# A change to a kernel

A Trainium2 kernel in raw Bass for eight cores. Each change is traced through the code before it is run; then its result is given, and at the end why.

## The inputs

From the reference program:

~~~python
kernel_name = 'mk_recurrent_d1_jaxref_2048_3e6a37'
~~~

The reference program's inputs, by name, type and shape, before any split over the cores:

~~~text
L0_attn_x: float32 [8, 2048, 2048]
L0_attn_Wq: float32 [2048, 4096]
L0_attn_Wk: float32 [2048, 1024]
L0_attn_Wv: float32 [2048, 512]
L0_attn_Wo: float32 [2048, 2048]
L0_attn_lq1: float32 [16, 128]
L0_attn_lq2: float32 [16, 128]
L0_attn_lk1: float32 [16, 128]
L0_attn_lk2: float32 [16, 128]
L0_attn_rms_w: float32 [128]
L0_ffn_w_up: float32 [4096, 2048]
L0_ffn_w_down: float32 [2048, 4096]
~~~

## The kernel

This version passes the check below. Parts that the changes do not touch are left out, as marked.

~~~python
import itertools
import numpy as np
import ml_dtypes
import concourse.bass as bass
import concourse.mybir as mybir
from concourse.bass_utils import run_bass_kernel_spmd
from concourse.alu_op_type import AluOpType as AO
from contextlib import ExitStack
F32 = mybir.dt.float32
BF16 = mybir.dt.bfloat16
I8 = mybir.dt.int8
W8 = mybir.dt.float8e4
AF = mybir.ActivationFunctionType
AX = mybir.AxisListType.X
T = 2048
E = 2048
H = 16
KVH = 4
NEG = -1e34
LAM = 0.8 - 0.6 * float(np.exp(-0.3 * 0))
CR = 1.0 - LAM
IFF = 4096
NE = E // 128
# ... lines 24 to 30 stand in the diff
    ang = th[:, None] * np.arange(T, dtype=np.float64)[None, :]
    cos, sin = np.cos(ang), np.sin(ang)
    tri = np.where(np.arange(128)[None, :] > np.arange(128)[:, None],
                   NEG, 0.0).astype(ml_dtypes.bfloat16)
    ii, jj = np.meshgrid(np.arange(128), np.arange(128), indexing="ij")
    v = (ii & jj).astype(np.int64)
    par = np.zeros((128, 128), dtype=np.int64)
    while v.max() > 0:
        par ^= (v & 1)
        v >>= 1
    h128 = np.where(par == 0, 1.0, -1.0)
    return {"cos": cos.astype(np.float32), "sin": sin.astype(np.float32), "tri": tri,
            "h128b": h128.astype(ml_dtypes.bfloat16),
            "nh128b": (-h128).astype(ml_dtypes.bfloat16),
# ... lines 45 to 60 left out
        self.sem, self.n = sem, 0
# ... lines 62 to 65 left out
def build_program():
    nc = bass.Bass("TRN2", target_bir_lowering=False)
    dt = lambda n, sh, ty, kind: nc.dram_tensor(n, sh, ty, kind=kind).ap()
    x = dt("x", [T, E], F32, "ExternalInput")
# ... lines 70 to 76 left out
    cosd = dt("cosd", [128, T], F32, "ExternalInput")
    sind = dt("sind", [128, T], F32, "ExternalInput")
# ... lines 79 to 89 left out
    out = dt("out", [T, E], F32, "ExternalOutput")
    xq_h = dt("xq_h", [128, NE * T], BF16, "Internal")
    qk_h = dt("qk_h", [20, 128, 2, T], BF16, "Internal")
    xnT_h = dt("xnT_h", [128, NE * T], BF16, "Internal")
    attT_h = dt("attT_h", [128, H * T], BF16, "Internal")
    s_h = dt("s_h", [T, E], BF16, "Internal")
    wu8_h = dt("wu8_h", [128, 32, 16, 128], W8, "Internal")
    wd8_h = dt("wd8_h", [128, 4, 32, 512], W8, "Internal")
    with ExitStack() as st:
        sbuf = lambda n, sh, ty: st.enter_context(nc.sbuf_tensor(n, sh, ty))
        sem = lambda n: st.enter_context(nc.semaphore(n))
# ... lines 101 to 109 left out
        tri_s = sbuf("tri_s", [128, 128], BF16)
# ... lines 111 to 113 left out
        idn_s = sbuf("idn_s", [128, 128], BF16)
# ... lines 115 to 118 left out
        epsidn_s = sbuf("epsidn_s", [128, 128], F32)
# ... lines 120 to 122 left out
        with ExitStack() as pa:
            with ExitStack() as px:
                xn = px.enter_context(nc.sbuf_tensor("xn", [128, 16, T], BF16, side="right"))
# ... lines 126 to 132 left out
def _lambda(nc, sem, dve, g):
    loaded, mul, mm, ex, sub, rep = (sem("l_" + n) for n in
                                     ("ld", "mul", "mm", "ex", "sub", "rep"))
    with ExitStack() as ph:
        sb = lambda n, sh: ph.enter_context(nc.sbuf_tensor(n, sh, F32))
        pt = lambda n: ph.enter_context(nc.psum_tensor(n, [128, 512], F32))
        l = [sb(f"lam_l{i}", [128, 16]) for i in range(4)]
        row1, row2, lamrow = sb("row1", [1, 16]), sb("row2", [1, 16]), sb("lamrow", [1, 16])
        p0, p1, p2 = pt("p0"), pt("p1"), pt("p2")
        loads = [(g["tri_s"], g["trid"]), (g["h128b_s"], g["h128bd"]),
                 (g["h128f_s"], g["h128fd"]), (g["idn_s"], g["idnd"]),
                 (g["onr"], g["ones_rd"]), (g["onc"], g["ones_cd"]),
                 (g["rms_s"], g["rmswd"]), (g["eps1_s"], g["eps1d"]),
                 (g["ones_s"], g["onesd"]), (g["epsidn_s"], g["epsidnd"]),
                 (g["idf_s"], g["idfd"]), (g["nh128b_s"], g["nh128bd"])] + list(zip(l, g["lqk"]))
        with nc.Block() as blk:
            @blk.sync
            def _(e):
# ... lines 151 to 153 left out
            def _(e):
# ... lines 155 to 157 left out
                e.wait_ge(ex, 1)
                dve(e, e.tensor_sub(lamrow[:, :], row1[:, :], row2[:, :]))
                e.tensor_scalar(lamrow[:, :], lamrow[:, :], float(LAM), -1.0, AO.add,
                                AO.mult).then_inc(sub, 1)
            @blk.tensor
            def _(e):
# ... lines 164 to 172 left out
            def _(e):
                e.wait_ge(mm, 1)
                e.activation(row1[:, :], p0[0:1, 0:16], AF.Exp)
                e.activation(row2[:, :], p1[0:1, 0:16], AF.Exp).then_inc(ex, 1)
                e.wait_ge(mm, 2)
                e.copy(out=g["neglam"][:, :], in_=p2[:, 0:16]).then_inc(rep, 1)
def _front(nc, sem, dve, xn, g):
    ld = [sem(f"n_ld{i}") for i in range(3)]
    var, sdv, ngd, xnd, tp, xe = (sem("n_" + n) for n in ("var", "sd", "ng", "xn", "tp", "xe"))
    mm, ev, bf, mxd, mt, dgd, rep, qd, cvd = (
        sem("h_" + n) for n in ("mm", "ev", "bf", "mx", "mt", "dg", "rep", "q", "cv"))
    qst = [sem(f"h_qst{i}") for i in range(2)]
    wl = [sem(f"w_ld{i}") for i in range(3)]
    red, col, wmm, rt, wrep = (sem("w_" + n) for n in ("red", "col", "mm", "rt", "rep"))
# ... lines 187 to 189 left out
    with ExitStack() as ph:
        sb = lambda n, sh, ty=F32: ph.enter_context(nc.sbuf_tensor(n, sh, ty))
        two = lambda n, sh, ty=F32: [sb(f"{n}{i}", sh, ty) for i in range(2)]
        pt = lambda n, sh, ty=F32: ph.enter_context(nc.psum_tensor(n, sh, ty))
        xt = [sb(f"xt{i}", [128, 2048]) for i in range(3)]
        bst, mv, sd, rstd, negmr = (two(n, [128, k]) for n, k in
                                    (("bst", 24), ("mv", 2), ("sd", 1), ("rstd", 1), ("negmr", 1)))
# ... lines 197 to 199 left out
        diag = mx
# ... lines 201 to 205 left out
        psT = [pt(f"psNT{i}", [128, 8, 128], BF16) for i in range(2)]
        psH = [pt(f"psNH{i}", [128, 512]) for i in range(4)]
        psX, psR = pt("psNX", [128, 512]), pt("psNR", [128, 512])
        with nc.Block() as blk:
            @blk.gpsimd
            def _(e):
# ... lines 212 to 218 left out
            def _(e):
# ... lines 220 to 239 left out
            def _(e):
                def turn(c):
                    for t in range(4 * c, 4 * c + 4):
                        e.wait_ge(xnd, t + 1)
                        for i in range(2):
                            n = 2 * t + i
                            if n >= 2:
                                e.wait_ge(xe, n - 1)
                            for j in range(8):
                                op = e.transpose(psT[n % 2][:, j, :],
                                                 xnb[t % 2][:, (8 * i + j) * 128:(8 * i + j + 1) * 128],
                                                 g["idn_s"][:, :])
                            op.then_inc(tp, 1)
# ... lines 253 to 264 left out
                def scale(c):
# ... lines 266 to 273 left out
                    e.matmul(psR[:, :], g["ones_s"][:, :], diag[:, :], start=True,
                             stop=True).then_inc(rep, 1)
                turn(0)
                turn(1)
                for c in range(4):
                    hadamard(c)
                    if c + 2 < 4:
                        turn(c + 2)
                    scale(c)
                for k in range(2):
                    e.wait_ge(col, k + 1)
# ... lines 285 to 294 left out
            def _(e):
                def evacuate(t):
                    for i in range(2):
                        e.wait_ge(tp, 2 * t + i + 1)
                        e.copy(out=xn[:, 8 * i:8 * i + 8, t * 128:(t + 1) * 128],
                               in_=psT[i][:, :, :]).then_inc(xe, 1)
                def normalise(c):
                    for t in range(4 * c, 4 * c + 4):
                        p = t % 2
                        e.wait_ge(var, t + 1)
                        e.activation(sd[p][:, :], mv[p][:, 1:2], AF.Sqrt,
                                     bias=g["eps1_s"][:, :]).then_inc(sdv, 1)
                        e.wait_ge(ngd, t + 1)
                        if t >= 2:
                            e.wait_ge(tp, 2 * (t - 1))
                        e.activation(xnb[p][:, :], xt[t % 3][:, :], AF.Identity,
                                     bias=negmr[p][:, :], scale=rstd[p][:, :]).then_inc(xnd, 1)
                        if t % 4:
                            evacuate(t - 1)
                    evacuate(4 * c + 3)
                def half(c):
# ... lines 316 to 330 left out
                half(0)
                for c in range(4):
                    if c + 2 < 4:
                        normalise(c + 2)
                    if c + 1 < 4:
                        half(c + 1)
                    widen(c)
                for k, src in enumerate((psH[2], psH[3], psX)):
# ... lines 339 to 341 left out
            def _(e):
                jobs = iter(range(64))
                def magnitudes(n):
                    for j in itertools.islice(jobs, n):
# ... lines 346 to 348 left out
                def statistics(c):
                    for t in range(4 * c, 4 * c + 5):
# ... lines 351 to 360 left out
                        if t > 4 * c:
# ... lines 362 to 365 left out
                            dve(e, e.reciprocal(rstd[p][:, :], sd[p][:, :]))
                            e.scalar_tensor_tensor(negmr[p][:, :], mv[p][:, 0:1], -1.0, rstd[p][:, :],
                                                   AO.mult, AO.mult).then_inc(ngd, 1)
                            magnitudes(2)
                def last_stage(c):
                    Wc = W[c % 2]
                    for k in range(8):
# ... lines 373 to 377 left out
                        op = e.tensor_tensor(Wc[:, k, :], Wc[:, k, :], psH[n % 4][:, :], AO.add)
# ... lines 379 to 387 left out
                def quantise(c):
# ... lines 389 to 396 left out
                    for i in range(4):
                        op = e.tensor_scalar(diag[:, i * 128:(i + 1) * 128], g["idf_s"][:, :],
                                             rm1[:, i:i + 1], 127.0, AO.mult, AO.mult)
# ... lines 400 to 404 left out
                    for q in range(4):
                        op = e.tensor_tensor(qi[:, 4 * q:4 * q + 4, :], W[c % 2][:, 4 * q:4 * q + 4, :],
                                             psR[:, :].unsqueeze(1).broadcast_to([128, 4, 512]), AO.mult)
# ... lines 408 to 418 left out
                for k in range(2):
                    e.reduce_sum(cols[k][:, :], acc[:, 32 * k:32 * k + 32], axis=AX).then_inc(col, 1)
                for k in range(2):
                    e.wait_ge(wmm, k + 1)
                    dve(e, e.tensor_scalar(ws[k][:, :], psH[k][0:1, 0:1], 1.0 / NW_ELEM, 1e-5,
                                           AO.mult, AO.max))
# ... lines 425 to 429 left out
def _project(nc, sem, dve, xn, vg, g):
    pj, fa, fb, rope, vm, ve, vl, tab, td, tc8 = (
        sem("p_" + n) for n in ("pj", "fa", "fb", "rope", "vm", "ve", "vl", "tab", "td", "tc"))
    ul, tl, ts = ([sem(f"p_{n}{i}") for i in range(4)] for n in ("ul", "tl", "ts"))
    st, xst = [sem(f"p_st{i}") for i in range(2)], sem("p_xst")
    qk_h, wqk, wv, xnT_h = g["qk_h"], g["wqk"], g["wv"], g["xnT_h"]
    rws, wu8, wd8 = (g["rwsu"], g["rwsd"]), g["wu8_h"], g["wd8_h"]
    with ExitStack() as ph:
        sb = lambda n, sh, ty=F32: ph.enter_context(nc.sbuf_tensor(n, sh, ty))
        wu = [sb(f"wu{i}", [128, 16, 256], BF16) for i in range(4)]
        wvs = sb("wvs", [128, 16, 512], BF16)
        cosT, sinT = sb("cosT", [128, T]), sb("sinT", [128, T])
        r1, r2, r3, r4 = ([sb(f"r{k}{i}", [128, 512]) for i in range(2)] for k in range(1, 5))
        qk = [sb(f"qk{i}", [128, 2, T], BF16) for i in range(2)]
# ... lines 444 to 446 left out
        pt = lambda n: ph.enter_context(nc.psum_tensor(n, [128, 512], F32))
        psP = [[pt(f"psP{i}{k}") for k in range(2)] for i in range(3)]
        psV = [pt(f"psV{i}") for i in range(2)]
        UNITS = [5 * gr + i for gr in range(KVH) for i in range(5) if i == 0 or 4 * gr + i - 1 < H1]
        NU, NP, NJ = len(UNITS), 4 * len(UNITS), 128
        SLOTS = [("p", p) for p in range(8)] + [("v", i) for i in range(8)] + \
            [("p", p) for p in range(8, NP)]
        def due(j):
            return 1 + j * (len(SLOTS) - 3) // NJ
# ... lines 456 to 463 left out
        with nc.Block() as blk:
            @blk.sync
            def _(e):
# ... lines 467 to 479 left out
                for j in range(NJ):
                    if j in (16, 32, 48, 64):
                        c = slice(4 * (j // 16 - 1), 4 * (j // 16))
                        e.dma_start(out=xnT_h.rearrange("p (f t) -> p f t", f=16)[:, c, :],
# ... lines 484 to 493 left out
            def _(e):
                def load(u):
                    if u >= 4:
                        e.wait_ge(pj, 8 * (u - 3))
                    for q in range(4):
                        e.dma_start(out=wu[u % 4][:, 4 * q:4 * q + 4, :],
# ... lines 500 to 515 left out
            def _(e):
                def project(p):
                    u, c = p // 4, p % 4
                    if c == 0:
                        e.wait_ge(ul[u % 4], 64 * (u // 4 + 1))
                    for part, free in enumerate((fa, fb)):
                        if p >= 3:
                            e.wait_ge(free, p - 2)
                        for k in range(16):
                            op = e.matmul(psP[p % 3][part][:, :], wu[u % 4][:, k, part * 128:(part + 1) * 128],
                                          xn[:, k, c * 512:(c + 1) * 512], start=(k == 0), stop=(k == 15))
                        op.then_inc(pj, 1)
# ... lines 528 to 536 left out
                for kind, i in SLOTS:
                    if kind == "p":
                        project(i)
# ... lines 540 to 543 left out
            def _(e):
                def ternary(j):
# ... lines 546 to 548 left out
                    e.activation(w8i[j % 4][:, :], w32[j % 4][:, :], AF.Copy,
                                 scale=rws[j // 64][:, :]).then_inc(td, 1)
                j = 0
                for s, (kind, i) in enumerate(SLOTS):
# ... lines 553 to 556 left out
                    while j < NJ and due(j) <= s:
# ... lines 558 to 560 left out
            def _(e):
                def rotate(p):
                    u, c, b = p // 4, p % 4, p % 2
                    (A, B), sl = psP[p % 3], slice(c * 512, (c + 1) * 512)
                    e.wait_ge(pj, 2 * p + 1)
                    e.tensor_tensor(r1[b][:, :], A[:, :], cosT[:, sl], AO.mult)
                    e.tensor_tensor(r3[b][:, :], A[:, :], sinT[:, sl], AO.mult).then_inc(fa, 1)
                    e.wait_ge(pj, 2 * p + 2)
                    e.tensor_tensor(r2[b][:, :], B[:, :], sinT[:, sl], AO.mult)
                    e.tensor_tensor(r4[b][:, :], B[:, :], cosT[:, sl], AO.mult).then_inc(fb, 1)
                    if c == 0 and u >= 2:
                        e.wait_ge(st[u % 2], 16 * (u // 2))
                    e.wait_ge(fb, p + 1)
                    e.tensor_tensor(qk[u % 2][:, 0, sl], r1[b][:, :], r2[b][:, :], AO.subtract)
                    e.tensor_tensor(qk[u % 2][:, 1, sl], r3[b][:, :], r4[b][:, :], AO.add).then_inc(rope, 1)
                def clip(j):
# ... lines 577 to 579 left out
                    to, src = w8t[j % 4][:, :], w8i[j % 4][:, :]
                    if j < 64:
                        to = to.rearrange("p (o k c) -> p k o c", o=2, k=4)
                        src = src.rearrange("p (k o c) -> p k o c", k=4, o=2)
                    e.tensor_scalar(to, src, 1.0, -1.0, AO.min, AO.max, saturate=False).then_inc(tc8, 1)
                e.wait_ge(tab, 32)
                j = 0
                for s, (kind, i) in enumerate(SLOTS):
                    if kind == "p":
                        if i >= 2:
                            e.wait_ge(rope, i - 1)
                        rotate(i)
                    while j < NJ and due(j) <= s - 1:
                        clip(j)
                        j += 1
# ... lines 595 to 623 stand in the diff
        cs = [sb(f"cs{i}", [128, 2, 512]) for i in range(2)]
# ... lines 625 to 633 stand in the diff
            pieces.append([(b, min(8, qt + 1 - b)) for b in range(0, qt + 1, 8)])
            first.append(first[-1] + len(pieces[t]))
# ... lines 636 to 648 stand in the diff
                    if h % 4 == 0:
                        if h >= 8:
                            e.wait_ge(en[1], first[16 * (h - 4)])
                        unit(kg[h // 4 % 2], 5 * (h // 4), kvl[h // 4 % 2])
                    if h >= 2:
                        e.wait_ge(en[1], first[16 * (h - 1)])
                    if h >= H1:
                        for i in range(2):
                            e.wait_ge(sd[i], 16 * 2 * (h - H1 + 1))
                    unit(qh[h % 2], row(h), ql[h % 2])
                def tables(p):
                    c = p % 4
                    if p >= 2:
                        e.wait_ge(rope, p - 1)
                    for k, src in enumerate((cosd, sind)):
                        e.dma_start(out=cs[p % 2][:, k, :],
                                    in_=src[:, c * 512:(c + 1) * 512]).then_inc(cl[p % 2], 16)
                def store(p):
                    e.wait_ge(rope, p + 1)
                    c = p % 4
                    e.dma_start(out=qk_h[row(H1 + p // 4)][:, :, c * 512:(c + 1) * 512],
                                in_=qs[p % 2][:, :, :]).then_inc(sd[p % 2], 16)
                def tokens(p):
                    if p >= 2:
                        e.wait_ge(pj, 2 * (p - 1))
                    for q in range(4):
                        e.dma_start(out=xa[p % 2][:, 4 * q:4 * q + 4, :],
                                    in_=xnT_h.rearrange("p (f t) -> p f t", f=16)[
                                        :, 4 * q:4 * q + 4, p % 4 * 512:p % 4 * 512 + 512]
                                    ).then_inc(xl[p % 2], 16)
                head(0)
                for p in range(2):
                    tokens(p)
                    tables(p)
# ... lines 683 to 689 stand in the diff
                        tokens(p + 2)
                    store(p)
                    if p + 2 < NP:
                        tables(p + 2)
                for h in range(h, 16):
                    head(h)
            @blk.tensor
            def _(e):
                def project(p, part, k):
# ... lines 699 to 795 stand in the diff
                    ks, r = (t % 16 + 1) * 128, t % 4
# ... lines 797 to 835 stand in the diff
                        e.wait_ge(sd[p % 2], 16 * (p // 2))
                    dve(e, e.tensor_tensor(qs[p % 2][:, 0, :], r1[:, :], r2[:, :], AO.subtract))
                    e.tensor_tensor(r1[:, :], B[:, :], cos, AO.mult).then_inc(fb, 1)
                    e.wait_ge(fb, p + 1)
                    e.tensor_tensor(qs[p % 2][:, 1, :], r3[:, :], r1[:, :], AO.add).then_inc(rope, 1)
# ... lines 841 to 847 stand in the diff
                    if len(pieces[t]) == 2:
                        dve(e, e.tensor_add(Zs[:, two], z, Za[:, four + 2:four + 4]))
                        z = Zs[:, two]
                    dve(e, e.reciprocal(R[:, two], z))
                    dve(e, e.scalar_tensor_tensor(cf[:, one], R[:, 2 * r + 1:2 * r + 2],
                                                  g["neglam"][:, h:h + 1], z[:, 0:1],
                                                  AO.mult, AO.mult))
                    dve(e, e.tensor_scalar(e1[:, 0:ks], e1[:, 0:ks], cf[:, one], None, AO.mult))
                    e.wait_ge(dg, t + 1)
                    e.tensor_add(e0[:, 0:ks], e0[:, 0:ks], e1[:, 0:ks]).then_inc(dif, 1)
                def evacuate(t):
                    m, q = t // 4, t % 4
                    for i, (b, nb) in enumerate(pieces[t]):
                        n = first[t] + i
                        e.wait_ge(tp, n + 1)
# ... lines 863 to 869 stand in the diff
                        e.wait_ge(sqd, m)
                        e.wait_ge(atd, m)
                    e.tensor_copy(araw[:, :], psAt[:, :]).then_inc(ar, 1)
                def normed(m):
                    e.wait_ge(rsd, m + 1)
                    e.wait_ge(ar, m + 1)
                    if m >= 2:
                        e.wait_ge(ast[m % 2], 16 * (m // 2))
# ... lines 878 to 895 stand in the diff
                    if i >= 3:
                        e.wait_ge(pj, 8 * (i - 2))
                    for q in range(4):
                        e.dma_start(out=wu[i % 3][:, 4 * q:4 * q + 4, :],
                                    in_=wqk[row(H1 + i), :, 4 * q:4 * q + 4, :]).then_inc(ul[i % 3], 16)
                def diagonal(t):
                    qt = t % 16
# ... lines 903 to 921 stand in the diff
                                in_=att[m % 2][:, :]).then_inc(ast[m % 2], 16)
                for i in range(3):
                    unit_load(i)
# ... lines 925 to 938 stand in the diff
    mm, ev = sem("o_mm"), sem("o_ev")
    wl, al = ([sem(f"o_{n}{i}") for i in range(4)] for n in ("wl", "al"))
    sto = [sem(f"o_st{i}") for i in range(4)]
    wo, s_h, attT_h = g["wo"], g["s_h"], g["attT_h"]
    with ExitStack() as ph:
        sb = lambda n, sh: ph.enter_context(nc.sbuf_tensor(n, sh, BF16))
        wos = [sb(f"wos{i}", [128, 16, 512]) for i in range(4)]
        atc = [sb(f"atc{i}", [128, 16, 512]) for i in range(4)]
        sstg = [sb(f"sstg{i}", [128, 512]) for i in range(4)]
        psS = [ph.enter_context(nc.psum_tensor(f"psS{i}", [128, 512], F32)) for i in range(4)]
        with nc.Block() as blk:
            @blk.gpsimd
            def _(e):
# ... lines 952 to 957 left out
            def _(e):
# ... lines 959 to 972 left out
            def _(e):
# ... lines 974 to 979 left out
            def _(e):
# ... lines 981 to 992 left out
def _ffn(nc, sem, dve, g):
    xl, rl, sq, mm, hm, ev, qd, cv = (sem("f_" + n) for n in
                                      ("xl", "rl", "sq", "mm", "hm", "ev", "q", "cv"))
    mxd, mt, dgd, rep, bet = (sem("f_" + n) for n in ("mx", "mt", "dg", "rep", "bet"))
# ... lines 997 to 1002 left out
    with ExitStack() as ph:
        sb = lambda n, sh, ty=F32: ph.enter_context(nc.sbuf_tensor(n, sh, ty))
        pt = lambda n, sh, ty=F32: ph.enter_context(nc.psum_tensor(n, sh, ty))
# ... lines 1006 to 1013 left out
        mx, diag = sb("fmx", [128, 512]), sb("fdiag", [128, 512])
# ... lines 1015 to 1020 left out
        psU = [pt(f"psU{i}", [128, 512]) for i in range(2)]
        psH = [pt(f"psHf{i}", [128, 512]) for i in range(2)]
        psD = [pt(f"psD{i}", [128, 512]) for i in range(4)]
# ... lines 1024 to 1035 left out
        with nc.Block() as blk:
            @blk.sync
            def _(e):
# ... lines 1039 to 1043 left out
                def up_first(c):
                    if c:
                        e.wait_ge(mm, NG * c)
                    for q in range(4):
                        e.dma_start(out=xq[:, 4 * q:4 * q + 4, :],
                                    in_=xq_h.rearrange("p (f t) -> p f t", f=16)[
                                        :, 4 * q:4 * q + 4, c * 512:(c + 1) * 512]).then_inc(xl, 16)
# ... lines 1051 to 1105 left out
            def _(e):
# ... lines 1107 to 1115 left out
                def up(c):
                    e.wait_ge(xl, 64 * (c + 1))
                    for o in range(NG):
# ... lines 1119 to 1132 left out
                        elif o:
# ... lines 1134 to 1142 left out
                def spread_scale(c):
                    e.wait_ge(dgd, c + 1)
                    e.wait_ge(ev, NG * (c + 1))
                    e.matmul(psR[c][:, :], g["ones_s"][:, :], diag[:, :], start=True,
# ... lines 1147 to 1175 left out
            def _(e):
# ... lines 1177 to 1188 left out
                def up(c):
                    for o in range(NG):
# ... lines 1191 to 1208 left out
                        first = 18 if c == 1 else 1
                        if c and first <= o < first + 8:
                            if c == 1 and o == first:
                                e.wait_ge(hm, NG + 16)
                            convert(c - 1, o - first)
                    leave(NG * c + NG - 1)
                def gate(c):
                    for m in range(16 * c, 16 * c + 16):
# ... lines 1217 to 1222 left out
                        e.activation(gb[m % 2][:, :], psD[i][:, :], AF.Silu,
                                     scale=beta[c % 2][:, i:i + 1]).then_inc(sg, 1)
# ... lines 1225 to 1232 left out
            def _(e):
                def inner(r, by):
                    a, t = W[:, 4 * r:4 * r + 4, :], W[:, 4 * by:4 * by + 4, :]
                    pa_, pt_ = (v.rearrange("p (i two) c -> p i two c", two=2) for v in (a, t))
                    e.tensor_tensor(pt_[:, :, 0, :], pa_[:, :, 0, :], pa_[:, :, 1, :], AO.add)
                    dve(e, e.tensor_tensor(pt_[:, :, 1, :], pa_[:, :, 0, :], pa_[:, :, 1, :],
                                           AO.subtract))
                    e.tensor_tensor(a[:, 0:2, :], t[:, 0:2, :], t[:, 2:4, :], AO.add)
                    dve(e, e.tensor_tensor(a[:, 2:4, :], t[:, 0:2, :], t[:, 2:4, :], AO.subtract))
                def outer(i, j, k, l):
                    a, b, p, m = (W[:, 4 * q:4 * q + 4, :] for q in (i, j, k, l))
                    e.tensor_tensor(p, a, b, AO.add)
                    dve(e, e.tensor_tensor(m, a, b, AO.subtract))
                reg = [W[:, 4 * q:4 * q + 4, :] for q in where]
                for c in range(4):
# ... lines 1248 to 1265 left out
                    dve(e, e.tensor_scalar(thr, thr, g["rwsu"][:, :], None, AO.mult))
                    dve(e, e.scalar_tensor_tensor(thr, thr, 64e-5 * 127.0 ** 2 * 2048.0, thr,
                                                  AO.mult, AO.mult))
# ... lines 1269 to 1278 left out
                    for i in range(4):
                        op = e.tensor_scalar(diag[:, i * 128:(i + 1) * 128], g["idf_s"][:, :],
                                             rm2[:, i:i + 1], 127.0, AO.mult, AO.mult)
# ... lines 1282 to 1285 left out
                    dve(e, e.tensor_tensor(bt, m1, m1, AO.mult))
                    dve(e, e.tensor_tensor(bt, bt, m2[:, :], AO.mult))
                    e.tensor_scalar(bt, bt, g["combo_s"][:, :], None, AO.mult).then_inc(bet, 1)
# ... lines 1289 to 1291 left out
                    for r in turns:
                        e.tensor_tensor(K2i[:, 4 * r:4 * r + 4, :], reg[r],
                                        psR[c][:, :].unsqueeze(1).broadcast_to([128, 4, 512]),
                                        AO.mult).then_inc(qd, 1)
            @blk.gpsimd
            def _(e):
                for m in range(64):
# ... lines 1299 to 1302 left out
                    e.tensor_tensor(gb[m % 2][:, :], gb[m % 2][:, :], sx[:, i, :],
                                    AO.mult).then_inc(pm, 1)
                    e.wait_ge(pm, m + 1)
                    e.tensor_tensor(xo[j % 2][:, i, :], gb[m % 2][:, :], xo[j % 2][:, i, :],
                                    AO.add).then_inc(pa, 1)
def _prep_inputs(L0_attn_x, L0_attn_Wq, L0_attn_Wk, L0_attn_Wv, L0_attn_Wo,
# ... lines 1309 to 1316 left out
    wupT = np.ascontiguousarray(np.asarray(L0_ffn_w_up, dtype=f32).T)
    wdnT = np.ascontiguousarray(np.asarray(L0_ffn_w_down, dtype=f32).T)
    base = {
        "wqk": wqk, "wv": wv, "wo": wo, "wupT": wupT, "wdnT": wdnT,
        "lq1": np.ascontiguousarray(np.asarray(L0_attn_lq1, dtype=f32).T),
        "lq2": np.ascontiguousarray(np.asarray(L0_attn_lq2, dtype=f32).T),
        "lk1": np.ascontiguousarray(np.asarray(L0_attn_lk1, dtype=f32).T),
        "lk2": np.ascontiguousarray(np.asarray(L0_attn_lk2, dtype=f32).T),
# ... lines 1325 to 1348 left out
~~~

## The check

Each version is built for the chip and then run in the instruction-level simulator with its race detector on. The run must end, and the outputs must be finite and agree with the reference within bounds. A version can fail by a data race, a semaphore race, a deadlock, NaN or inf, wrong values, a read of memory that it has not written, or a refusal by the build. The simulator fills memory that was never written with NaN and refuses most reads of bytes that still belong to an earlier tile.

## Change 1, to the kernel above

~~~diff
--- before.py
+++ after.py
@@ -24,7 +24,7 @@
 NF2 = IFF // 128
 NW_ELEM = float(E * IFF)
 C0 = 1.0 / (127.0 ** 3 * 2048.0 * 64.0)
-H1 = 8
+H1 = 10
 ISQ = float(1.0 / np.sqrt(128.0))
 def _host_consts():
     th = 10000.0 ** (-np.arange(128, dtype=np.float64) / 128.0)
@@ -595,29 +595,29 @@
                 for j in range(j, NJ):
                     clip(j)
 def _attention(nc, sem, dve, pool, vg, g):
+    kvl, ql = ([sem(f"a_{n}{i}") for i in range(2)] for n in ("kvl", "ql"))
     en, ex = ([sem(f"a_{n}{c}") for c in range(2)] for n in ("en", "ex"))
-    dg, dif, ysd, tp, tv = (sem("a_" + n) for n in ("dg", "dif", "ysd", "tp", "tv"))
+    dg, dif, ysd, dzd, tp, tv = (sem("a_" + n) for n in ("dg", "dif", "ysd", "dzd", "tp", "tv"))
     av, ar, sqd, ss, lnd, rsd, atd = (sem("a_" + n) for n in
                                       ("av", "ar", "sq", "ss", "ln", "rs", "at"))
     pj, fa, fb, rope = (sem("q_" + n) for n in ("pj", "fa", "fb", "rope"))
-    cl, sd, xl, ast, kvl, ql = ([sem(f"q_{n}{i}") for i in range(2)]
-                                for n in ("cl", "sd", "xl", "ast", "kvl", "ql"))
+    cl, sd, xl, ast = ([sem(f"q_{n}{i}") for i in range(2)] for n in ("cl", "sd", "xl", "ast"))
     ul = [sem(f"q_ul{i}") for i in range(3)]
     qk_h, attT_h, wqk, cosd, sind = (g[n] for n in ("qk_h", "attT_h", "wqk", "cosd", "sind"))
-    xnT_h = g["xnT_h"]
-    tri_s, idn_s = g["tri_s"], g["idn_s"]
-    NT, NM, SK, NP, PACE = 256, 64, 2, 4 * (16 - H1), 6 if H1 <= 8 else 8
+    xnT_h, tri_s, idn_s = g["xnT_h"], g["tri_s"], g["idn_s"]
+    NT, NM, SK, NP = 256, 64, 2, 4 * (16 - H1)
     with ExitStack() as ph:
         sb = lambda n, sh, ty=F32: ph.enter_context(nc.sbuf_tensor(n, sh, ty))
         pt = lambda n, sh, ty=F32: ph.enter_context(nc.psum_tensor(n, sh, ty))
-        kg = [sb(f"kg{i}", [128, 2, T], BF16) for i in range(2)]
-        qh = [sb(f"qh{i}", [128, 2, T], BF16) for i in range(2)]
-        eb = [[sb(f"eb{c}{i}", [128, T], BF16) for i in range(4 - 2 * c)] for c in range(2)]
+        kg = [sb(f"kg{i}", [128, 2 * T], BF16) for i in range(2)]
+        qh = [sb(f"qh{i}", [128, 2 * T], BF16) for i in range(2)]
+        eb = [[sb(f"eb{c}{i}", [128, T], BF16) for i in range(4 - c)] for c in range(2)]
         P = [sb(f"P{i}", [128, T], BF16) for i in range(2)]
         PT = [sb("PT0", [128, 12, 512], BF16), sb("PT1", [128, 16, 512], BF16)]
-        Za, Zs, R, cf, Z2, zz = (sb(n, [128, k]) for n, k in
-                                 (("Za", 16), ("Zs", 8), ("R", 8), ("cf", 4), ("Z2", 16), ("zz", 4)))
-        araw, sqb, dz, rsb = (sb(n, [128, 512]) for n in ("araw", "sqb", "dz", "rsb"))
+        Za, Zs, R, cf, Z2 = sb("Za", [128, 16]), sb("Zs", [128, 8]), sb("R", [128, 8]), \
+            sb("cf", [128, 4]), sb("Z2", [128, 4])
+        dz = [sb(f"dz{i}", [128, 512]) for i in range(2)]
+        araw, sqb, lnb, rsb = (sb(n, [128, 512]) for n in ("araw", "sqb", "lnb", "rsb"))
         att = [sb(f"att{i}", [128, 512], BF16) for i in range(2)]
         xa = [sb(f"xa{i}", [128, 16, 512], BF16) for i in range(2)]
         wu = [sb(f"wa{i}", [128, 16, 256], BF16) for i in range(3)]
@@ -625,9 +625,9 @@
         r1, r2, r3 = (sb(n, [128, 512]) for n in ("ra", "rb", "rc"))
         qs = [sb(f"qs{i}", [128, 2, 512], BF16) for i in range(2)]
         psE = [pt(f"psE{c}", [128, 1024]) for c in range(2)]
-        psT, psAt = pt("psPT", [128, 8, 128], BF16), pt("psAt", [128, 512])
-        psP = [pt(f"psQ{i}", [128, 512]) for i in range(2)]
-        psSS = psAt
+        psT = [pt(f"psPT{i}", [128, 8, 128], BF16) for i in range(2)]
+        psAt, psP = pt("psAt", [128, 512]), pt("psQ", [128, 512])
+        psSS = psP
         pieces, first = [], [0]
         for t in range(NT):
             qt = t % 16
@@ -636,13 +636,13 @@
         def row(h):
             return 5 * (h // 4) + h % 4 + 1
         def due(s):
-            return min(32 * NP, 32 * s // PACE)
+            return min(32 * NP, max(0, 16 * ((s - 3) // 4) + min(16, 8 * ((s - 3) % 4))))
         with nc.Block() as blk:
             @blk.sync
             def _(e):
                 def unit(to, u, landed):
                     for half in range(2):
-                        e.dma_start(out=to[64 * half:64 * half + 64, :, :],
+                        e.dma_start(out=to[64 * half:64 * half + 64, :].rearrange("r (c t) -> r c t", c=2),
                                     in_=qk_h[u].rearrange("(c r) f t -> f r c t", c=2)[half]
                                     ).then_inc(landed, 16)
                 def head(h):
@@ -683,7 +683,7 @@
                 head(1)
                 h = 2
                 for p in range(NP):
-                    while h < 16 and 16 * (h - 1) <= PACE * (p + 1):
+                    while h < 16 and 16 * (h - 1) <= 8 * p + 9:
                         head(h)
                         h += 1
                     if p + 2 < NP:
@@ -699,97 +699,112 @@
                     if k == 0 and part == 0:
                         e.wait_ge(ul[p // 4 % 3], 64 * (p // 12 + 1))
                         e.wait_ge(xl[p % 2], 64 * (p // 2 + 1))
-                    if k == 0 and p:
-                        e.wait_ge((fa, fb)[part], p)
-                    op = e.matmul(psP[part][:, :], wu[p // 4 % 3][:, k, part * 128:(part + 1) * 128],
+                    if k == 0 and part == 1:
+                        e.wait_ge(fa, p + 1)
+                    elif k == 0 and p:
+                        e.wait_ge(fb, p)
+                    if k == 0 and 2 * p + part >= 2:
+                        e.wait_ge(lnd, 2 * p + part - 1)
+                    op = e.matmul(psP[:, :], wu[p // 4 % 3][:, k, part * 128:(part + 1) * 128],
                                   xa[p % 2][:, k, :], start=(k == 0), stop=(k == 15))
                     if k == 15:
                         op.then_inc(pj, 1)
-                done = [0]
-                def fill(upto):
-                    for n in range(done[0], upto):
-                        project(n // 32, n % 32 // 16, n % 16)
-                    done[0] = max(done[0], upto)
-                def energies(t, i):
+                def energies(t, beside, share):
                     h, qt = t // 16, t % 16
                     kp, qp = kg[(h // 4) % 2], qh[h % 2]
-                    if qt == 0 and i == 0:
+                    if qt == 0:
                         e.wait_ge(ql[h % 2], 32 * (h // 2 + 1))
-                        if h % 4 == 0:
-                            e.wait_ge(kvl[h // 4 % 2], 32 * (h // 8 + 1))
-                    b, nb = pieces[t][i]
-                    n = first[t] + i
-                    for c in range(2):
-                        if n:
-                            e.wait_ge(ex[c], n)
-                        for b4 in range(0, nb, 4):
-                            k = min(4, nb - b4)
-                            diag = b + b4 + k == qt + 1
-                            op = e.matmul(psE[c][:, b4 * 128:(b4 + k) * 128],
-                                          qp[:, c, qt * 128:(qt + 1) * 128],
-                                          kp[:, c, (b + b4) * 128:(b + b4 + k) * 128],
-                                          start=True, stop=not diag)
-                            if diag:
-                                op = e.matmul(psE[c][:, (b4 + k - 1) * 128:(b4 + k) * 128],
-                                              idn_s[:, :], tri_s[:, :], start=False, stop=True)
-                        op.then_inc(en[c], 1)
+                    if t % 64 == 0:
+                        e.wait_ge(kvl[(h // 4) % 2], 32 * (h // 8 + 1))
+                    for i, (b, nb) in enumerate(pieces[t]):
+                        n = first[t] + i
+                        for c in range(2):
+                            if n:
+                                e.wait_ge(ex[c], n)
+                            for b4 in range(0, nb, 4):
+                                k = min(4, nb - b4)
+                                col = c * T + (b + b4) * 128
+                                diag = b + b4 + k == qt + 1
+                                op = e.matmul(psE[c][:, b4 * 128:(b4 + k) * 128],
+                                              qp[:, c * T + qt * 128:c * T + (qt + 1) * 128],
+                                              kp[:, col:col + k * 128], start=True, stop=not diag)
+                                if diag:
+                                    op = e.matmul(psE[c][:, (b4 + k - 1) * 128:(b4 + k) * 128],
+                                                  idn_s[:, :], tri_s[:, :], start=False, stop=True)
+                            op.then_inc(en[c], 1)
+                            for _ in itertools.islice(beside, share):
+                                pass
                 def turn(t, i):
                     b, nb = pieces[t][i]
                     n = first[t] + i
                     e.wait_ge(ysd, t + 1)
-                    if n:
-                        e.wait_ge(tv, n)
+                    if n >= 2:
+                        e.wait_ge(tv, n - 1)
                     for j in range(nb):
-                        op = e.transpose(psT[:, j, :], P[t % 2][:, (b + j) * 128:(b + j + 1) * 128],
+                        op = e.transpose(psT[n % 2][:, j, :], P[t % 2][:, (b + j) * 128:(b + j + 1) * 128],
                                          idn_s[:, :])
-                    op.then_inc(tp, 1)
+                        if j == nb - 1:
+                            op.then_inc(tp, 1)
+                        if j % 2:
+                            yield
                 def values(m, part):
                     gr, nk = m // 16, 4 * (m % 4) + 4
+                    lo, hi = nk * part // 2, nk * (part + 1) // 2
                     if part == 0:
                         e.wait_ge(tv, first[4 * m + 4])
                         if m:
-                            e.wait_ge(lnd, m)
-                    for kt in range(nk * part // 2, nk * (part + 1) // 2):
+                            e.wait_ge(ar, m)
+                    for kt in range(lo, hi):
                         q0 = max(0, kt - (nk - 4)) * 128
                         op = e.matmul(psAt[:, q0:512], vg[:, kt, gr * 128:(gr + 1) * 128],
                                       PT[m % 2][:, kt, q0:512], start=(kt == 0), stop=(kt == nk - 1))
-                    if part:
-                        op.then_inc(av, 1)
+                        if kt == nk - 1:
+                            op.then_inc(av, 1)
+                        yield
                 def sumsq(m):
                     e.wait_ge(sqd, m + 1)
+                    if m + 1 < 2 * NP:
+                        e.wait_ge((fb, fa)[m % 2], (m + 1) // 2 + 1)
+                    elif m:
+                        e.wait_ge(lnd, m)
                     e.matmul(psSS[:, :], g["ones_s"][:, :], sqb[:, :], start=True,
                              stop=True).then_inc(ss, 1)
-                energies(0, 0)
-                for s in range(NT + 12):
-                    m, part = divmod(s - 10, 4)
-                    if part == 0 and 0 <= m < NM:
-                        sumsq(m)
-                    if s + 1 < NT:
-                        energies(s + 1, 0)
+                def work(s):
                     if 3 <= s < NT + 3:
-                        turn(s - 3, 0)
-                    fill((due(s) + due(s + 1)) // 2)
-                    if s + 1 < NT and len(pieces[s + 1]) > 1:
-                        energies(s + 1, 1)
-                    if 3 <= s < NT + 3 and len(pieces[s - 3]) > 1:
-                        turn(s - 3, 1)
+                        yield from turn(s - 3, 0)
                     m, part = divmod(s - 7, 4)
                     if 0 <= m < NM and part < 2:
-                        values(m, part)
-                    fill(due(s + 1))
+                        yield from values(m, part)
+                    if 3 <= s < NT + 3 and len(pieces[s - 3]) > 1:
+                        yield from turn(s - 3, 1)
+                    for n in range(due(s), due(s + 1)):
+                        project(n // 32, n % 32 // 16, n % 16)
+                        yield
+                    if 0 <= m < NM and part == 3:
+                        sumsq(m)
+                        yield
+                def amount(s):
+                    m, part = divmod(s - 7, 4)
+                    return due(s + 1) - due(s) + (4 * (s % 16) + 4) // 8 + \
+                        (2 * (m % 4) + 2 if 0 <= m < NM and part < 2 else 0)
+                energies(0, iter(()), 0)
+                for s in range(NT + 12):
+                    beside = work(s)
+                    if s + 1 < NT:
+                        energies(s + 1, beside, amount(s) // (2 * len(pieces[s + 1])) + 1)
+                    for _ in beside:
+                        pass
             @blk.scalar
             def _(e):
                 def first_exp(t):
                     if t >= 4:
                         e.wait_ge(ysd, t - 3)
-                    if t >= 2:
-                        e.wait_ge(dif, t - 1)
                     for i, (b, nb) in enumerate(pieces[t]):
                         n = first[t] + i
                         for c in range(2):
                             e.wait_ge(en[c], n + 1)
                             a = (t % 4) * 4 + 2 * i + c
-                            e.activation(eb[c][t % (4 - 2 * c)][:, b * 128:(b + nb) * 128],
+                            e.activation(eb[c][t % (4 - c)][:, b * 128:(b + nb) * 128],
                                          psE[c][:, 0:nb * 128], AF.Exp, scale=ISQ,
                                          accum_out=Za[:, a:a + 1]).then_inc(ex[c], 1)
                 def second_exp(t):
@@ -797,39 +812,42 @@
                     e.wait_ge(dif, t + 1)
                     if t >= 2:
                         e.wait_ge(tp, first[t - 1])
-                    if t >= 16:
-                        e.wait_ge(sqd, t // 4 - 3)
+                    if t >= 4:
+                        e.wait_ge(dzd, t - 3)
                     e.activation(P[t % 2][:, 0:ks], eb[0][t % 4][:, 0:ks], AF.Exp,
                                  scale=R[:, 2 * r:2 * r + 1],
-                                 accum_out=Z2[:, t % 16:t % 16 + 1]).then_inc(ysd, 1)
+                                 accum_out=Z2[:, r:r + 1]).then_inc(ysd, 1)
                 def inv_rms(m):
                     e.wait_ge(ss, m + 1)
                     if m:
+                        e.wait_ge(rsd, m)
+                    e.activation(lnb[:, :], psSS[:, :], AF.Ln,
+                                 scale=1.0 / (128.0 * CR * CR)).then_inc(lnd, 1)
+                    if m:
                         e.wait_ge(atd, m)
-                        e.wait_ge(rsd, m)
-                    e.activation(rsb[:, :], psSS[:, :], AF.Ln,
-                                 scale=1.0 / (128.0 * CR * CR)).then_inc(lnd, 1)
                     e.wait_ge(lnd, m + 1)
-                    e.activation(rsb[:, :], rsb[:, :], AF.Exp, scale=-0.5).then_inc(rsd, 1)
+                    e.activation(rsb[:, :], lnb[:, :], AF.Exp,
+                                 scale=-0.5).then_inc(rsd, 1)
                 for s in range(NT + 12):
                     if s < NT:
                         first_exp(s)
                     if s >= SK and s - SK < NT:
                         second_exp(s - SK)
-                    m, part = divmod(s - 10, 4)
+                    m, part = divmod(s - 11, 4)
                     if part == 0 and 0 <= m < NM:
                         inv_rms(m)
             @blk.vector
             def _(e):
-                def rotate(p):
-                    A, B = psP
-                    cos, sin = (cs[p % 2][:, k, :] for k in range(2))
+                def rotate_even(p):
+                    A, (cos, sin) = psP, (cs[p % 2][:, k, :] for k in range(2))
                     e.wait_ge(cl[p % 2], 32 * (p // 2 + 1))
                     e.wait_ge(pj, 2 * p + 1)
                     if p:
                         e.wait_ge(rope, p)
                     e.tensor_tensor(r1[:, :], A[:, :], cos, AO.mult)
                     e.tensor_tensor(r3[:, :], A[:, :], sin, AO.mult).then_inc(fa, 1)
+                def rotate_odd(p):
+                    B, (cos, sin) = psP, (cs[p % 2][:, k, :] for k in range(2))
                     e.wait_ge(pj, 2 * p + 2)
                     dve(e, e.tensor_tensor(r2[:, :], B[:, :], sin, AO.mult))
                     if p >= 2:
@@ -841,7 +859,7 @@
                 def combine(t):
                     h, ks, r = t // 16, (t % 16 + 1) * 128, t % 4
                     one, two, four = slice(r, r + 1), slice(2 * r, 2 * r + 2), 4 * r
-                    e0, e1 = eb[0][t % 4], eb[1][t % 2]
+                    e0, e1 = eb[0][t % 4], eb[1][t % 3]
                     e.wait_ge(ex[0], first[t + 1])
                     e.wait_ge(ex[1], first[t + 1])
                     z = Za[:, four:four + 2]
@@ -863,7 +881,7 @@
                         if m >= 2:
                             e.wait_ge(av, m - 1)
                         e.tensor_copy(PT[m % 2][:, b:b + nb, q * 128:(q + 1) * 128],
-                                      psT[:, 0:nb, :]).then_inc(tv, 1)
+                                      psT[n % 2][:, 0:nb, :]).then_inc(tv, 1)
                 def raw(m):
                     e.wait_ge(av, m + 1)
                     if m:
@@ -878,18 +896,20 @@
                     e.scalar_tensor_tensor(att[m % 2][:, :], araw[:, :], g["rms_s"][:, :], rsb[:, :],
                                            AO.mult, AO.mult).then_inc(atd, 1)
                 for s in range(NT + 14):
+                    if s >= 3 and s - 3 < NT:
+                        evacuate(s - 3)
                     m, part = divmod(s - 9, 4)
                     if part == 0 and 0 <= m < NM:
                         raw(m)
-                    if 3 <= s < NT + 3:
-                        evacuate(s - 3)
-                    m, part = divmod(s - 11, 4)
+                    m, part = divmod(s - 12, 4)
                     if part == 0 and 0 <= m < NM:
                         normed(m)
                     if s < NT:
                         combine(s)
-                    if s % PACE == PACE - 1 and s // PACE < NP:
-                        rotate(s // PACE)
+                    if s >= 4 and s % 8 == 4 and s // 8 < NP:
+                        rotate_even(s // 8)
+                    if s >= 8 and s % 8 == 0 and s // 8 <= NP:
+                        rotate_odd(s // 8 - 1)
             @blk.gpsimd
             def _(e):
                 def unit_load(i):
@@ -903,19 +923,21 @@
                     e.wait_ge(ex[0], first[t + 1])
                     d = eb[0][t % 4][:, qt * 128:(qt + 1) * 128]
                     e.tensor_tensor(d, d, tri_s[:, :], AO.add).then_inc(dg, 1)
+                def eps_diagonal(t):
+                    m, q, r = t // 4, t % 4, t % 4
+                    e.wait_ge(ysd, t + 1)
+                    if m >= 2:
+                        e.wait_ge(sqd, m - 1)
+                    e.tensor_scalar(dz[m % 2][:, q * 128:(q + 1) * 128], g["epsidn_s"][:, :],
+                                    Z2[:, r:r + 1], Z2[:, r:r + 1],
+                                    AO.mult, AO.mult).then_inc(dzd, 1)
                 def squares(m):
-                    z = Z2[:, 4 * (m % 4):4 * (m % 4) + 4]
-                    e.wait_ge(ysd, 4 * m + 4)
-                    pool(e, e.tensor_tensor(zz[:, :], z, z, AO.mult))
                     e.wait_ge(ar, m + 1)
                     if m:
                         e.wait_ge(ss, m)
                     pool(e, e.tensor_tensor(sqb[:, :], araw[:, :], araw[:, :], AO.mult))
-                    for i in range(4):
-                        op = e.tensor_scalar(dz[:, i * 128:(i + 1) * 128], g["epsidn_s"][:, :],
-                                             zz[:, i:i + 1], None, AO.mult)
-                    pool(e, op)
-                    e.tensor_tensor(sqb[:, :], sqb[:, :], dz[:, :], AO.add).then_inc(sqd, 1)
+                    e.wait_ge(dzd, 4 * m + 4)
+                    e.tensor_tensor(sqb[:, :], sqb[:, :], dz[m % 2][:, :], AO.add).then_inc(sqd, 1)
                 def save_att(m):
                     e.wait_ge(atd, m + 1)
                     e.dma_start(out=attT_h[:, m * 512:(m + 1) * 512],
@@ -925,14 +947,16 @@
                 for s in range(NT + 14):
                     if s < NT:
                         diagonal(s)
+                    if s >= SK + 1 and s - SK - 1 < NT:
+                        eps_diagonal(s - SK - 1)
                     m, part = divmod(s - 9, 4)
                     if part == 0 and 0 <= m < NM:
                         squares(m)
-                    m, part = divmod(s - 12, 4)
+                    m, part = divmod(s - 13, 4)
                     if part == 0 and 0 <= m < NM:
                         save_att(m)
-                    if s and s % (4 * PACE) == 0 and s // (4 * PACE) + 2 < 16 - H1:
-                        unit_load(s // (4 * PACE) + 2)
+                    if s and s % 32 == 0 and s // 32 + 2 < 16 - H1:
+                        unit_load(s // 32 + 2)
                 for i in range(2):
                     e.wait_ge(ast[i], 16 * 32)
 def _wo(nc, sem, g):
~~~

### Trace

1. Hunks in order.
- H1 8 to 10: _project UNITS, attention NP.
- Semaphores: kvl/ql renamed, dzd new; PACE gone.
- Buffers: kg/qh flat [128,4096]; eb[1] 2 to 3; dz doubled; lnb new; Z2 16 to 4 columns; zz gone.
- PSUM: psT two banks; psP one bank, shared with psSS; psAt alone.
- due, unit and the head schedule are new.
- PE: project, energies, turn, values, sumsq and a generator `work`.
- Scalar: first_exp loses its dif wait; second_exp gains dzd; inv_rms uses lnb.
- Vector: rotate split into even and odd; order changed.
- GpSimd: eps_diagonal, squares, unit_load timing.

2. H1=10. UNITS holds 5+5+3+1=14 entries, so _project has NP=56 and 64 SLOTS; due(127)=1+127*61//128=61, below 63. Rows written there are K rows and heads 0..9; attention writes row(10..15) through `row(H1 + p // 4)`, p 0..23. Every row has one writer.

3. Space. KiB: kg 16, qh 16, eb 28, P 8, PT 28, dz 4, araw/sqb/lnb/rsb 8, att 2, xa 32, wu 24, cs 8, r 6, qs 4: 184, or 188,416 B. Small tiles 160 B. vg as indexed (16 by 512 bf16) 16,384 B. The named constants come to about 3.7 KB. That is about 208,700 B against the Trainium skill's 208 KiB, 212,992 B. It fits as far as the printed lines show; the constants' allocations are partly left out. PSUM: psE 2+2 banks, psT 1+1, psAt 1, psP 1: exactly 8.

4. Is the flat unit view right? `"r (c t) -> r c t"` places c at column c*T; energies reads `c * T + qt * 128` and `c * T + (b + b4) * 128`. The layout agrees.

5. Does psP survive its three users? due(3)=0, due(4)=8, due(5)=16, due(7)=16, due(9)=32: half j runs in PE steps 3+4j and 4+4j. sumsq(m) runs at step 4m+10, after half m+1 and before half m+2.
- Half j≥2 waits `lnd` ≥ j-1, so sumsq(j-2) has been read.
- Half 2p+1 waits fa ≥ p+1; half 2p waits fb ≥ p.
- sumsq(0) waits fb ≥ 1 (half 1 read), sumsq(1) fa ≥ 2 (half 2), sumsq(46) fb ≥ 24 (half 47), sumsq(47) lnd ≥ 47.
An open projection group is never cut by sumsq's start=True. The Trainium skill's PSUM page makes two engines in one bank an error; here ScalarE's Ln and VectorE's rotates are separated through these waits.

6. Do those waits close a cycle? rotate_even(p) is at DVE step 8p+4, rotate_odd(p) at 8p+8; halves 2p and 2p+1 end in those same PE steps. PE step 8p+7 waits lnd ≥ 2p, from inv_rms(2p-1) at Act step 8p+7. That needs sumsq at PE 8p+6, squares at GpSimd 8p+5, raw at DVE 8p+5, and values at PE 8p+4. Act step 8p+7's second_exp(8p+5) needs combine(8p+5) at DVE 8p+5 and turn(8p+3) at PE 8p+6. All earlier. Half 2p at PE 8p+3 needs Act 8p+3, likewise supported by PE 8p+2. Last: s=192 gives rotate_odd(23), 24 ≤ NP; s=188 gives rotate_even(23).

7. Can `work(s)`, run between the en[0] and en[1] matmuls of energies(s+1), wait on first_exp(s+1)? turn(s-3) needs ysd from Act step s-1; values needs evacuate at DVE step s-1; project needs at most the end of Act step s; sumsq needs GpSimd step s-1. None needs Act step s+1.

8. The removed `dif` wait in first_exp: may eb[1][t%3] be overwritten while combine(t-3) reads it? Act has already run second_exp(t-3), which waits `dif` ≥ t-2, so combine(t-3) is done. Za's slot t-4 is covered by the same wait. eb[0][t%4] and R's slot are covered by `ysd` ≥ t-3. No gap opens.

9. psT: turn n waits tv ≥ n-1, so evacuation n-2 has left bank n%2; evacuation reads bank n%2 after tp ≥ n+1. PT reuse waits av ≥ m-1. P[t%2] reuse waits tp ≥ first[t-1], which is turn(t-2) complete. For two pieces, piece 1's n-2 is the previous row's last piece, evacuated a DVE step earlier. Bounds: PT0 holds nk 4 and 12, PT1 8 and 16, with nothing past the end.

10. values part 0 waits `ar` ≥ m: is that enough now that lnd is dropped there? psSS no longer lives in psAt, so raw(m-1) is its last reader, at DVE step 4m+5, ahead of PE step 4m+7.

11. Z2 with four columns: second_exp(t) waits dzd ≥ t-3, thus eps_diagonal(t-4) has read slot r. eps_diagonal waits ysd ≥ t+1, and sqd ≥ m-1 before writing dz[m%2], whose last reader was squares(m-2). squares waits dzd ≥ 4m+4 before the add, and the sqb product passes through pool. The two pointer scalars share a dtype (both are fp32), as the Trainium skill's scalar rule needs on VectorE; on GpSimd the operands are SBUF only. Value: epsidn*Z2*Z2, equal to the old epsidn*zz.

12. inv_rms: Ln writes lnb after rsd ≥ m (the last Exp read it), Exp reads after lnd ≥ m+1, and rsb is written after atd ≥ m. normed(m) moves to DVE step 4m+12, after Act's 4m+11; raw(m+1) at 4m+13 needs atd ≥ m+1, already issued. save_att at 4m+13 follows.

13. rotate split: r1 and r3 span DVE steps 8p+4 to 8p+8. The next rotate_even waits rope ≥ p+1 before rewriting them; r2 is waited for through dve before the subtract. No other user touches r1 to r3.

14. Sync. head(h) comes at p=2h-3 (8p+9 ≥ 16(h-1)); head(2) at p=1 waits for energies(15), PE step 14, and tokens(3) behind it is needed at PE step 27. tokens(p+2) needs pj ≥ 2(p+1), PE step 8p+8, for use at 8p+19. head(10) at p=17 needs sd ≥ 32 each, stores 0..3, already issued. head(14) and head(15) follow store(23) at DVE step 192; they are needed at PE steps 223 and 239. sd totals 12*16=192=32*6. kg slot 0 for h=8 waits first[64]. Each kvl/ql count is ordered by PE's own waits before the next load.

15. unit_load(3) at GpSimd step 32 waits pj ≥ 8, half 7 at PE step 32, which needs GpSimd no later than step 31. Loads 3, 4, 5 come at 32, 64, 96; six units in all. Tails: sumsq(63) at 262, inv_rms 263, normed 264, save_att 265, all inside the loops.

16. No fault was found. The riskiest new access is the psP bank shared by projection and sumsq, closed by `e.wait_ge(lnd, 2 * p + part - 1)` and `e.wait_ge((fb, fa)[m % 2], (m + 1) // 2 + 1)`. The remaining doubt is the narrow SBUF margin of step 3. The forecast is that it passes.

Verdict before the run: it passes the check (chance of passing: 86 in 100).

### Result

The version passed the check. It also gave the right result on a Trainium2 chip.

## Why change 1 passed

A near version deadlocked:

~~~text
DeadlockException: Deadlock detected!
simulate(): machine quiescent with 5 timeline(s) still parked — deadlock:
  Core 0: PE waits for DVE, DVE waits for PE.
  Core 0: PE is stuck at I-6765 (EventSemaphore, just before kernel.py:770): q_fa (Sem183) is 1 and must be >= 2. DVE I-17342 (TensorTensor, kernel.py:848) would add 1, but comes 43 instructions after I-17299, where DVE is stuck; 22 more instructions would add to it.
  Core 0: DVE is stuck at I-17299 (EventSemaphore, just before kernel.py:883): a_tp (Sem173) is 8 and must be >= 9. PE I-6782 (Matmult, kernel.py:744) would add 1, but comes 17 instructions after I-6765, where PE is stuck; 375 more instructions would add to it.
[cut]
~~~

From that version to this one:

~~~diff
--- before.py
+++ after.py
@@ -764,6 +764,6 @@
                 def sumsq(m):
                     e.wait_ge(sqd, m + 1)
-                    if m + 3 <= 2 * NP:
-                        e.wait_ge((fa, fb)[m % 2], (m + 2) // 2 + 1)
+                    if m + 1 < 2 * NP:
+                        e.wait_ge((fb, fa)[m % 2], (m + 1) // 2 + 1)
                     elif m:
                         e.wait_ge(lnd, m)
~~~

The riskiest place is the one bank that projection and sumsq now share (`psSS = psP`). From `due`, half j of the projection is issued in PE steps 3+4j and 4+4j, and sumsq(m) in PE step 4m+10. So half m+1 stands before sumsq(m) on the tensor queue and half m+2 after it.

`e.wait_ge((fb, fa)[m % 2], (m + 1) // 2 + 1)` waits until VectorE has read half m+1. That half is already issued, so the wait can be met before sumsq overwrites the bank. In the other direction, half j waits `lnd` ≥ j-1, so the Ln has read sumsq(j-2).

The near version waited on half m+2. For m=0 that is `fa` ≥ 2, and the message shows PE parked at q_fa 1, needing 2. The second count comes from rotate_even(1), which needs half 2, queued on PE behind the wait. DVE was parked earlier still, at a_tp 8 needing 9: evacuate(8), whose transpose is also behind PE's wait. The rule comes from the code and the message: an in-order queue cannot wait for the result of work it issues later. What omitting the wait altogether would do is not run.

The trace in hindsight. The forecast was right. Step 5 decided it: it placed sumsq(m) between halves m+1 and m+2 and evaluated `fb ≥ 1`, `fa ≥ 2` and `fb ≥ 24`, all for halves already issued. Step 6 showed that the `lnd` chain closes no cycle, and step 16 named the very line that differs in the near version. The constants in step 3 ("about 3.7 KB") and the wait by `dve` and `pool` in steps 11 and 13 rested on left-out lines. The pass settles that the SBUF allocation fits, and the chip run that its result there is right.

To carry over. When two kinds of matmul come to share one PSUM bank, place both on the tensor queue by step number and check that the waits before each reuse together cover the last result already issued ahead of it, not just an older one, and that none of them names one queued behind it.
